# Transformer layer with contextual-position self-attention, cross-attention and feed-forward

A Trainium2 kernel in raw Bass, and a series of changes to it. Each change is traced through the code, then its result is given.

Self-attention runs 128 steps, one per head and pair of 128-row query tiles, while the keys, queries and values of the next head are projected one step at a time; eight prologue steps project head 0. TensorE fills the two PSUM buffers `ring[0]` and `ring[1]` in numbered slots, ScalarE empties them, and `slot_full` and `slot_out` count both sides. Logits go to the four banks of `Sc`; VectorE finds the row maxima and adds the position correction computed over a window of the last 176 keys, ScalarE takes the exponential, TensorE transposes the probabilities and multiplies them by `V`, and VectorE normalises the result. Cross-engine order inside a block is kept by counted semaphore waits, with `lo_done`, `hi_done` and `k_moved` ordering the split of keys and queries into high and low parts. `general_attention` holds a full-length path under a run-time flag, and `cross_and_ffn` finishes the layer.

## The inputs

The reference program's inputs, by name, type and shape:

~~~text
x: float32 [1, 2048, 256]
ctx_1024: float32 [1, 1601, 256]
L0_attn_Wq: float32 [256, 1024]
L0_attn_Wkv: float32 [256, 2048]
L0_attn_Wout: float32 [1024, 256]
L0_attn_b_out: float32 [256]
L0_attn_pos_emb: float32 [64, 64]
L0_xattn_Wq: float32 [256, 256]
L0_xattn_bq: float32 [256]
L0_xattn_Wk: float32 [256, 256]
L0_xattn_bk: float32 [256]
L0_xattn_Wv: float32 [256, 256]
L0_xattn_bv: float32 [256]
L0_xattn_Wo: float32 [256, 256]
L0_xattn_bo: float32 [256]
L0_ffn_U1: float32 [256, 64]
L0_ffn_V1: float32 [64, 1024]
L0_ffn_b1: float32 [1024]
L0_ffn_U2: float32 [1024, 64]
L0_ffn_V2: float32 [64, 256]
L0_ffn_b2: float32 [256]
~~~

## The kernel

This version passes the check below. Parts that the changes do not touch are left out, as marked.

~~~python
import concourse.bass as bass
from concourse import mybir
from contextlib import ExitStack
F32 = mybir.dt.float32
F32R = mybir.dt.float32r
I16 = mybir.dt.int16
I32 = mybir.dt.int32
ALU = mybir.AluOpType
ACT = mybir.ActivationFunctionType
AX = mybir.AxisListType
N, D = 2048, 256
H, C, T = 16, 64, 64
P = 128
NT = N // P
DC = D // P
BANK = 512
PAIRS = NT // 2
G = H * PAIRS
STEP = N // PAIRS
W = 176
BITS = 8
VW = C + 1
RND2 = 1.5 * 2.0 ** 24
TAIL = N - W
SATURATED = 2.0 * T - 3.0
SLOTS0 = 8 + 2 * PAIRS - 4
SLOTS = 10
LASTP = G - PAIRS
def wait_apart(eng, sem, value, waited):
    eng.wait_ge(sem, value)
    eng.sem_inc(waited, 1)
def slots_before(g, late):
    if late:
        return SLOTS0 + SLOTS * LASTP + 8 * (g - LASTP)
    return SLOTS0 + SLOTS * g
def attention(nc, A):
    x, Wq, Wkv, pos = A["x"], A["L0_attn_Wq"], A["L0_attn_Wkv"], A["L0_attn_pos_emb"]
    ident, attn, satmin, started, waited = A["ident"], A["attn"], A["satmin"], A["ident_ready"], A["waited"]
    with ExitStack() as ctx:
        def sb(name, shape, dt=F32):
            return ctx.enter_context(nc.sbuf_tensor(name, shape, dt))
        def pb(name, shape, dt=F32):
            return ctx.enter_context(nc.psum_tensor(name, shape, dt))
        def sem(name):
            return ctx.enter_context(nc.semaphore(name))
        xT = sb("xT", [P, DC, N])
        xv = sb("xv", [P, DC, 2 * P])
        wqk = sb("wqk", [P, DC, 2 * C])
        wv = sb("wv", [P, DC, C])
        q2 = sb("q2", [P, 2, N], F32R)
        k_hi = sb("k_hi", [P, 2, N], F32R)
        k_lo = sb("k_lo", [P, 2, N], F32R)
        stage = sb("stage", [P, STEP], F32R)
        V = sb("V", [P, 2, NT, VW])
        q_far = sb("q_far", [P, 2 * P], F32R)
        q_now = sb("q_now", [P, 2 * P], F32R)
        probs = sb("probs", [P, 2, N])
        probsT = sb("probsT", [P, 2, NT, P])
        posx = sb("posx", [P, T])
        table = sb("table", [P, T])
        table_hi = sb("table_hi", [P, T], F32R)
        table_lo = sb("table_lo", [P, T], F32R)
        tanh = sb("tanh", [P, 2, W])
        twoP = sb("twoP", [P, 2, W])
        cut = sb("cut", [P, 2, W])
        rnd = sb("rnd", [P, 2, W])
        flo = sb("flo", [P, 2, W])
        frac = sb("frac", [P, 2, W])
        dist = sb("dist", [P, 2, W], I16)
# ... lines 70 to 85 left out
        def E_of(i):
            return near[:, T * i:T * i + T]
        def win_of(i):
            return near[:, 2 * T + W * i:2 * T + W * (i + 1)]
# ... lines 90 to 92 left out
        xv_in = sem("xv_in")
        k_moved = sem("k_moved")
        far_in = sem("far_in")
        now_in = sem("now_in")
# ... lines 97 to 106 left out
        bank_full = sem("bank_full")
        exp_done = sem("exp_done")
        out_full = sem("out_full")
        dve_unit = sem("dve_unit")
        bias_ready = sem("bias_ready")
# ... lines 112 to 117 left out
        UNIT = 5
        CH = 8 + BITS + (BITS - 1) + 2
        @block.sync
        def _(sp):
# ... lines 122 to 124 left out
            def load_far(g):
                h, t = g // PAIRS, g % PAIRS
                sp.dma_start(q_far[:, :].bitcast(F32), q2[:, h % 2, bass.ds(t * 2 * P, 2 * P)].bitcast(F32)).then_inc(far_in, 16)
            def load_now(g):
                h, t = g // PAIRS, g % PAIRS
                sp.dma_start(q_now[:, :].bitcast(F32), q2[:, h % 2, bass.ds(t * 2 * P, 2 * P)].bitcast(F32)).then_inc(now_in, 16)
            def weights(h):
                sp.dma_start(wqk[:, :, 0:C],
                             Wq[:, bass.ds(h * C, C)].rearrange("(c p) n -> p c n", p=P)).then_inc(w_in, 16)
                sp.dma_start(wqk[:, :, C:2 * C],
                             Wkv[:, bass.ds(h * C, C)].rearrange("(c p) n -> p c n", p=P)).then_inc(w_in, 16)
                sp.dma_start(wv[:, :, :],
                             Wkv[:, bass.ds(H * C + h * C, C)].rearrange("(c p) n -> p c n", p=P)).then_inc(w_in, 16)
            def load_xv(s):
                sp.dma_start(xv[:, :, :], xT[:, :, bass.ds((s % PAIRS) * 2 * P, 2 * P)]).then_inc(xv_in, 16)
            def move_k(s):
                h, b = s // PAIRS, (s + 7) % PAIRS
                at = bass.ds(b * STEP, STEP)
                sp.dma_start(k_hi[0:C, h % 2, at].bitcast(F32), k_hi[C:P, h % 2, at].bitcast(F32)).then_inc(k_moved, 16)
                sp.dma_start(k_lo[0:C, h % 2, at].bitcast(F32), k_lo[C:P, h % 2, at].bitcast(F32)).then_inc(k_moved, 16)
                sp.dma_start(q2[C:P, h % 2, at].bitcast(F32), stage[0:C, :].bitcast(F32)).then_inc(k_moved, 16)
            weights(0)
            sp.wait_ge(slot_out, 8)
            load_xv(0)
            with sp.Fori(0, PAIRS) as s:
                wait_apart(sp, lo_done, s + 1, waited)
                move_k(s)
                wait_apart(sp, slot_full, s * 2 + 10, waited)
                load_xv(s + 1)
            weights(1)
            sp.wait_ge(k_moved, PAIRS * 48)
            load_far(0)
            load_now(0)
            sp.wait_ge(near_full, 1)
            load_far(1)
            def body(g, late=False, proj=True, far=True, now=True):
                base = slots_before(g, late)
                if far:
                    wait_apart(sp, near_full, g + 2, waited)
                    wait_apart(sp, k_moved, G * 48 if late else g * 48 + PAIRS * 48, waited)
                    load_far(g + 2)
                if proj:
                    wait_apart(sp, lo_done, g + (PAIRS + 1), waited)
                    move_k(g + PAIRS)
                    wait_apart(sp, slot_full, base + 6, waited)
                    load_xv(g + 1)
                if now:
                    wait_apart(sp, bank_full, g * 8 + 8, waited)
                    load_now(g + 1)
            with sp.Fori(0, LASTP // PAIRS - 1) as h:
                with sp.Fori(0, PAIRS) as t:
                    body(h * PAIRS + t)
                weights(h + 2)
            with sp.Fori(LASTP - PAIRS, LASTP) as g:
                body(g)
            with sp.Fori(LASTP, G - 2) as g:
                body(g, late=True, proj=False)
            body(G - 2, late=True, proj=False, far=False)
        @block.gpsimd
        def _(pool):
# ... lines 185 to 188 left out
            def body(c):
                pool.wait_ge(scanned, c * CH + CH)
                nc.gpsimd.tensor_tensor(prod[:, :, 1:W], frac[:, :, 1:W], z[:, 1, :, 1:W],
                                        ALU.mult).then_inc(prod_done, 1)
            with pool.Fori(0, G) as c:
                body(c)
        @block.scalar
        def _(act):
            for s in range(8):
                act.wait_ge(slot_full, s + 1)
                nc.scalar.activation(xT[:, s // 4, (s % 4) * BANK:(s % 4 + 1) * BANK], ring[s % 2][:, :],
                                     ACT.Copy).then_inc(slot_out, 1)
            act.wait_ge(consts, 1)
            act.wait_ge(dve_consts, 3)
            def project(s, base, k):
                h, b = s // PAIRS, (s + 7) % PAIRS
                act.wait_ge(slot_full, base + k + 1)
                at = bass.ds(b * STEP, STEP)
                nc.scalar.activation(q2[0:C, h % 2, at], ring[k % 2][0:C, 0:STEP], ACT.Copy, scale=C ** -0.5)
                nc.scalar.activation(k_hi[C:P, h % 2, at], ring[k % 2][C:P, 0:STEP], ACT.Copy)\
                    .then_inc(hi_done, 1)
                act.wait_ge(slot_full, base + k + 2)
                nc.scalar.activation(V[:, h % 2, bass.ds((s % PAIRS) * 2, 2), 0:C],
                                     ring[(k + 1) % 2][:, 0:2 * C].rearrange("p (t c) -> p t c", c=C),
                                     ACT.Copy).then_inc(slot_out, 2)
            def near_copy(c):
                act.wait_ge(near_full, c + 1)
                nc.scalar.activation(tanh[:, :, :],
                                     near[:, 2 * T:2 * T + 2 * W].rearrange("p (i w) -> p i w", w=W),
                                     ACT.Tanh, scale=0.5).then_inc(near_out, 1)
                nc.scalar.activation(z[:, 0, :, W - T:W],
                                     near[:, 0:2 * T].rearrange("p (i w) -> p i w", w=T),
                                     ACT.Copy).then_inc(near_out, 1)
            with act.Fori(0, PAIRS) as s:
                project(s, 8 + s * 2, 0)
            near_copy(0)
            act.wait_ge(scanned, 2)
            act.wait_ge(corr_done, 1)
            near_copy(1)
            def transposed(u, base, k):
                for s in range(4):
                    act.wait_ge(slot_full, base + k + s + 1)
                    nc.scalar.activation(probsT[:, u, 4 * s:4 * s + 4, :],
                                         ring[(k + s) % 2][:, :].rearrange("p (t q) -> p t q", q=P),
                                         ACT.Copy).then_inc(slot_out, 1)
            def exps(g, u):
                act.wait_ge(bias_ready, g * 2 + u + 1)
                for half in range(2):
                    cols = slice(half * 2 * BANK, (half + 1) * 2 * BANK)
                    nc.scalar.activation(probs[:, u, cols], Sc[:, cols], ACT.Exp,
                                         bias=nbias[:, u:u + 1]).then_inc(exp_done, 1)
            def body(g, late=False, first=False, proj=True, far=True):
                base = slots_before(g, late)
                k = 4
                if not first:
                    transposed(1, base, 0)
                exps(g, 0)
                if proj:
                    project(g + PAIRS, base, k)
                    k += 2
                transposed(0, base, k)
                exps(g, 1)
                if far:
                    act.wait_ge(corr_done, g + 2)
                    near_copy(g + 2)
            body(0, first=True)
            with act.Fori(1, LASTP) as g:
                body(g)
            with act.Fori(LASTP, G - 2) as g:
                body(g, late=True, proj=False)
            body(G - 2, late=True, proj=False, far=False)
            body(G - 1, late=True, proj=False, far=False)
            transposed(1, slots_before(G, True), 0)
        @block.tensor
        def _(pe):
            pe.wait_ge(started, 2)
            pe.wait_ge(x_in, 16)
            for s in range(8):
                if s >= 2:
                    pe.wait_ge(slot_out, s - 1)
                for j in range(4):
                    last = nc.tensor.transpose(ring[s % 2][:, j * P:(j + 1) * P],
                                               xs[:, (s % 4) * 4 + j, (s // 4) * P:(s // 4 + 1) * P],
                                               ident[:, :])
                last.then_inc(slot_full, 1)
            def project(s, base, k, weights_at):
                b = (s + 7) % PAIRS
                pe.wait_ge(w_in, weights_at)
                if k == 0:
                    wait_apart(pe, lo_done, s, waited)
                pe.wait_ge(slot_out, base + k - 1)
                for c in range(DC):
                    last = nc.tensor.matmul(ring[k % 2][:, 0:STEP], wqk[:, c, :],
                                            xT[:, c, bass.ds(b * STEP, STEP)],
                                            start=c == 0, stop=c == DC - 1)
                last.then_inc(slot_full, 1)
                pe.wait_ge(xv_in, s * 16 + 16)
                pe.wait_ge(slot_out, base + k)
                for i in range(2):
                    for c in range(DC):
                        last = nc.tensor.matmul(ring[(k + 1) % 2][:, i * C:(i + 1) * C],
                                                xv[:, c, i * P:(i + 1) * P], wv[:, c, :],
                                                start=c == 0, stop=c == DC - 1)
                last.then_inc(slot_full, 1)
            def window(c):
                h = c // PAIRS
                pe.wait_ge(far_in, c * 16 + 16)
                for i in range(2):
                    q = q_far[:, i * P:(i + 1) * P]
                    nc.tensor.matmul(E_of(i), q, table_hi[:, :], start=True, stop=False)
                    nc.tensor.matmul(E_of(i), q, table_lo[:, :], start=False, stop=True)
                    nc.tensor.matmul(win_of(i), q, k_hi[:, h % 2, TAIL:N], start=True, stop=False)
                    last = nc.tensor.matmul(win_of(i), q, k_lo[:, h % 2, TAIL:N], start=False, stop=True)
                last.then_inc(near_full, 1)
            pe.wait_ge(slot_out, 8)
            with pe.Fori(0, PAIRS) as s:
                project(s, 8 + s * 2, 0, 48)
            pe.wait_ge(tabled, 3)
            pe.wait_ge(k_moved, PAIRS * 48)
            window(0)
            pe.wait_ge(near_out, 2)
            window(1)
            BANKS = [0, 1, 3, 2]
            def logits(g, u, n):
                h, b = g // PAIRS, BANKS[n]
                for part, k in enumerate((k_hi, k_lo)):
                    last = nc.tensor.matmul(Sc[:, b * BANK:(b + 1) * BANK], q_now[:, u * P:(u + 1) * P],
                                            k[:, h % 2, b * BANK:(b + 1) * BANK],
                                            start=part == 0, stop=part == 1)
                last.then_inc(bank_full, 1)
            def transposes(u, base, k, s):
                pe.wait_ge(slot_out, base + k + s - 1)
                for j in range(4):
                    last = nc.tensor.transpose(ring[(k + s) % 2][:, j * P:(j + 1) * P],
                                               probs[:, u, (4 * s + j) * P:(4 * s + j + 1) * P], ident[:, :])
                last.then_inc(slot_full, 1)
            def outputs(g, u, base, k, wait_read=True):
                h = g // PAIRS
                if wait_read:
                    pe.wait_ge(out_read, g * 2 + u)
                for t in range(NT):
                    if t % 4 == 0:
                        pe.wait_ge(slot_out, base + k + t // 4 + 1)
                    last = nc.tensor.matmul(out[:, 0:VW], probsT[:, u, t, :], V[:, h % 2, t, :],
                                            start=t == 0, stop=t == NT - 1)
                last.then_inc(out_full, 1)
            def body(g, late=False, first=False, proj=True, far=True):
                base = slots_before(g, late)
                k = 4
                pe.wait_ge(now_in, g * 16 + 16)
                wait_apart(pe, k_moved, (g // PAIRS) * (PAIRS * 48) + PAIRS * 48, waited)
                for n in range(4):
                    if not first and n in (0, 2):
                        wait_apart(pe, exp_done, g * 4 - 1 + n // 2, waited)
                    logits(g, 0, n)
                    if not first:
                        transposes(1, base, 0, n)
                if not first:
                    outputs(g - 1, 1, base, 0)
                if proj:
                    project(g + PAIRS, base, k, (g // PAIRS) * 48 + 96)
                    k += 2
                for n in range(4):
                    if n in (0, 2):
                        wait_apart(pe, exp_done, g * 4 + 1 + n // 2, waited)
                    logits(g, 1, n)
                    if n == 0:
                        pe.wait_ge(exp_done, g * 4 + 2)
                        if proj:
                            wait_apart(pe, lo_done, g + (PAIRS + 1), waited)
                    transposes(0, base, k, n)
                outputs(g, 0, base, k, wait_read=not first)
                if far:
                    pe.wait_ge(near_out, g * 2 + 4)
                    window(g + 2)
            body(0, first=True)
            with pe.Fori(1, LASTP) as g:
                body(g)
            with pe.Fori(LASTP, G - 2) as g:
                body(g, late=True, proj=False)
            body(G - 2, late=True, proj=False, far=False)
            body(G - 1, late=True, proj=False, far=False)
            base = slots_before(G, True)
            pe.wait_ge(exp_done, 4 * G)
            for s in range(4):
                transposes(1, base, 0, s)
            outputs(G - 1, 1, base, 0)
        @block.vector
        def _(dve):
# ... lines 378 to 392 left out
            def after(c, n):
                wait_apart(dve, scanned, c * CH + n, waited)
            def scan_positions(c):
                dve.wait_ge(near_out, c * 2 + 1)
                for i in range(2):
                    nc.vector.tensor_tensor_scan(twoP[:, i, ::-1], tanh[:, i, ::-1], ones[:, :], -1.0,
                                                 ALU.add, ALU.add).then_inc(scanned, 1)
# ... lines 400 to 407 left out
            def scan_floors(c):
                after(c, 4)
                for i in range(2):
                    nc.vector.tensor_tensor_scan(flo[:, i, ::-1], twos[:, :], rnd[:, i, ::-1], RND2 - 2.0,
                                                 ALU.add, ALU.min).then_inc(scanned, 1)
            def fractions(c):
                after(c, 6)
                nc.vector.scalar_tensor_tensor(frac[:, :, :], flo[:, :, :], RND2, cut[:, :, :],
                                               ALU.subtract, ALU.subtract).then_inc(scanned, 1)
            def distances(c):
                nc.vector.tensor_tensor(dist[:, :, :], ramp[:, :, :], flo[:, :, :],
                                        ALU.subtract).then_inc(scanned, 1)
            def masks(c):
                after(c, 8)
                for b in reversed(range(BITS)):
                    nc.vector.tensor_scalar(mask[:, b, :, :], dist[:, :, :], 2 << b, None,
                                            ALU.bitwise_and).then_inc(scanned, 1)
            def shift(c, b):
                after(c, 8 + BITS + BITS - 1 - b)
                if b == 7:
                    wait_apart(dve, near_out, c * 2 + 2, waited)
                k = W - (1 << b)
                nc.vector.copy_predicated(z[:, 0, :, 0:k], mask[:, b, :, 0:k],
                                          z[:, 0, :, 1 << b:W]).then_inc(scanned, 1)
            def slopes(c):
                after(c, CH - 2)
                nc.vector.tensor_tensor(z[:, 1, :, 1:W], z[:, 0, :, 0:W - 1], z[:, 0, :, 1:W],
                                        ALU.subtract).then_inc(scanned, 1)
# ... lines 436 to 442 left out
            def corrections(c):
                dve.wait_ge(prod_done, c + 1)
                nc.vector.scalar_tensor_tensor(corr[:, :, 1:W], prod[:, :, 1:W], -0.5, z[:, 0, :, 1:W],
                                               ALU.mult, ALU.add).then_inc(corr_done, 1)
            def bank_max(g, u, n, b):
                dve.wait_ge(bank_full, g * 8 + (u * 4 + n + 1))
                nc.vector.tensor_reduce(mx[:, u, b:b + 1], Sc[:, b * BANK:(b + 1) * BANK], AX.X,
                                        ALU.max).then_inc(dve_unit, 1)
            def add_window(g, u):
                dve.wait_ge(bank_full, g * 8 + (u * 4 + 3))
                dve.wait_ge(corr_done, g + 1)
                nc.vector.tensor_tensor(Sc[:, TAIL + 1:N], Sc[:, TAIL + 1:N], corr[:, u, 1:W],
                                        ALU.add).then_inc(dve_unit, 1)
            def window_max(g, u):
                dve.wait_ge(dve_unit, (g * 2 + u) * UNIT + 3)
                bank_max(g, u, 2, 3)
            def bias(g, u):
                dve.wait_ge(dve_unit, (g * 2 + u) * UNIT + UNIT)
                nc.vector.tensor_reduce(nbias[:, u:u + 1], mx[:, u, :], AX.X, ALU.max,
                                        negate=True).then_inc(bias_ready, 1)
            def normalise(g, u):
                h, t = g // PAIRS, g % PAIRS
                dve.wait_ge(out_full, g * 2 + u + 1)
                nc.vector.reciprocal(rsum[:, u:u + 1], out[:, C:VW]).then_inc(rsum_done, 1)
                dve.wait_ge(rsum_done, g * 2 + u + 1)
                nc.vector.tensor_scalar(attn[:, t * 2 + u, bass.ds(h * C, C)], out[:, 0:C], rsum[:, u:u + 1],
                                        None, ALU.mult).then_inc(out_read, 1)
            def rests(s, par):
                h, b = s // PAIRS, (s + 7) % PAIRS
                at = bass.ds(b * STEP, STEP)
                wait_apart(dve, hi_done, s + 1, waited)
                wait_apart(dve, k_moved, s * 48, waited)
                nc.vector.scalar_tensor_tensor(stage[0:C, :], ring[par][0:C, 0:STEP], C ** -0.5,
                                               q2[0:C, h % 2, at].bitcast(F32), ALU.mult, ALU.subtract)
                nc.vector.tensor_tensor(k_lo[C:P, h % 2, at], ring[par][C:P, 0:STEP],
                                        k_hi[C:P, h % 2, at].bitcast(F32), ALU.subtract).then_inc(lo_done, 1)
            def body(g, first=False, chain=True, proj=True):
                c = g + 1
                if chain:
                    scan_positions(c)
                bank_max(g, 0, 0, 0)
                if chain:
                    round_positions(c)
                bank_max(g, 0, 1, 1)
                if chain:
                    scan_floors(c)
                add_window(g, 0)
                if chain:
                    fractions(c)
                    distances(c)
                window_max(g, 0)
                bank_max(g, 0, 3, 2)
                bias(g, 0)
                if chain:
                    masks(c)
                    for b in (7, 6, 5):
                        shift(c, b)
                if not first:
                    normalise(g - 1, 1)
                if chain:
                    shift(c, 4)
                if proj:
                    rests(g + PAIRS, 0)
                bank_max(g, 1, 0, 0)
                if chain:
                    shift(c, 3)
                bank_max(g, 1, 1, 1)
                if chain:
                    shift(c, 2)
                add_window(g, 1)
                if chain:
                    shift(c, 1)
                window_max(g, 1)
                if chain:
                    slopes(c)
                bank_max(g, 1, 3, 2)
                if chain:
                    last_shift(c)
                bias(g, 1)
                if chain:
                    corrections(c)
                normalise(g, 0)
            with dve.Fori(0, PAIRS) as s:
                rests(s, 0)
            dve.wait_ge(ramped, 2)
            scan_positions(0)
            round_positions(0)
            scan_floors(0)
            fractions(0)
            distances(0)
            masks(0)
            for b in (7, 6, 5, 4, 3, 2, 1):
                shift(0, b)
            slopes(0)
            last_shift(0)
            corrections(0)
            body(0, first=True)
            with dve.Fori(1, LASTP) as g:
                body(g)
            with dve.Fori(LASTP, G - 1) as g:
                body(g, proj=False)
            body(G - 1, chain=False, proj=False)
            normalise(G - 1, 1)
def general_attention(nc, A):
    x, Wq, Wkv, pos = A["x"], A["L0_attn_Wq"], A["L0_attn_Wkv"], A["L0_attn_pos_emb"]
    ident, attn, satmin, waited = A["ident"], A["attn"], A["satmin"], A["waited"]
    with ExitStack() as ctx:
        def sb(name, shape, dt=F32):
            return ctx.enter_context(nc.sbuf_tensor("all_" + name, shape, dt))
        def pb(name, shape, dt=F32):
            return ctx.enter_context(nc.psum_tensor("all_" + name, shape, dt))
        def sem(name):
            return ctx.enter_context(nc.semaphore("all_" + name))
# ... lines 556 to 565 left out
        V = sb("V", [P, NT, VW])
# ... lines 567 to 601 left out
        bias_ready = sem("bias_ready")
        exp_done = sem("exp_done")
        out_full = sem("out_full")
        rsum_done = sem("rsum_done")
        out_read = sem("out_read")
        X_SLOTS = 8
        PROJ = 2 * (N // BANK) + PAIRS
        HEAD = PROJ + 4 * NT
        STEPS = 6
        PIECES = 2 * (T - 1)
        block = ctx.enter_context(nc.Block())
        def needed(eng):
            eng.wait_ge(flag_ready, 1)
            return eng.value_load(flag[0:1, 0:1], min_val=0, max_val=1)
        @block.sync
        def _(sp):
            with sp.If(needed(sp) > 0):
# ... lines 619 to 625 left out
                sp.wait_ge(slot_out, X_SLOTS)
                with sp.Fori(0, H) as h:
                    wait_apart(sp, slot_full, h * HEAD + X_SLOTS, waited)
                    for dst, src, lo in ((wq, Wq, 0), (wk, Wkv, 0), (wv, Wkv, H * C)):
# ... lines 630 to 635 left out
        def _(act):
            with act.If(needed(act) > 0):
                def empty(n, par, dst, src, **kw):
                    act.wait_ge(slot_full, n + 1)
                    nc.scalar.activation(dst, src, ACT.Copy, **kw).then_inc(slot_out, 1)
                act.wait_ge(consts, 2)
                for s in range(X_SLOTS):
                    half, c = s // 4, s % 4 // 2
                    at = half * N // 2 + s % 2 * BANK
                    empty(s, s % 2, xT[:, c, at:at + BANK], ring[s % 2][:, :])
                with act.Fori(0, H) as h:
                    base = h * HEAD + X_SLOTS
                    for b in range(N // BANK):
# ... lines 649 to 652 left out
                    for s in range(PAIRS):
                        empty(base + (8 + s), s % 2, V[:, 2 * s:2 * s + 2, 0:C],
                              ring[s % 2][:, 0:2 * C].rearrange("p (t c) -> p t c", c=C))
                    with act.Fori(0, NT) as t:
                        u = h * NT + t
                        act.wait_ge(slot_out, h * HEAD + t * 4 + (X_SLOTS + PROJ))
# ... lines 659 to 663 left out
                        nc.scalar.activation(probs[:, :], enc[:, :], ACT.Exp, bias=nbias[:, 0:1])\
                            .then_inc(exp_done, 1)
                        for s in range(4):
                            empty(h * HEAD + t * 4 + (X_SLOTS + PROJ + s), s % 2, probsT[:, 4 * s:4 * s + 4, :],
                                  ring[s % 2][:, :].rearrange("p (t q) -> p t q", q=P))
        @block.tensor
        def _(pe):
            pe.wait_ge(sat_done, 1)
            nc.tensor.transpose(out[0:1, 0:P], satrow[:, 0:1], ident[:, :]).then_inc(sat_turned, 1)
            with pe.If(needed(pe) > 0):
# ... lines 674 to 683 left out
                pe.wait_ge(consts, 4)
                with pe.Fori(0, H) as h:
                    base = h * HEAD + X_SLOTS
                    wait_apart(pe, w_in, h * 48 + 48, waited)
# ... lines 688 to 695 left out
                    for s in range(PAIRS):
# ... lines 697 to 703 left out
                        last.then_inc(slot_full, 1)
                    with pe.Fori(0, NT) as t:
                        u = h * NT + t
                        wait_apart(pe, q_ready, u + 1, waited)
# ... lines 708 to 710 left out
                        nc.tensor.matmul(tab[:, 0:T], q_now[:, :], table[:, :], start=True, stop=True)\
                            .then_inc(logits_full, 1)
                        wait_apart(pe, exp_done, u + 1, waited)
                        for s in range(4):
                            wait_apart(pe, slot_out, h * HEAD + t * 4 + (X_SLOTS + PROJ + s - 1), waited)
# ... lines 716 to 721 left out
                        for k in range(NT):
                            last = nc.tensor.matmul(out[:, 0:VW], probsT[:, k, :], V[:, k, :],
                                                    start=k == 0, stop=k == NT - 1)
                        last.then_inc(out_full, 1)
        @block.gpsimd
        def _(pool):
            with pool.If(needed(pool) > 0):
                nc.gpsimd.memset(V[:, :, C:VW], 1.0).then_inc(consts, 1)
        @block.vector
        def _(dve):
# ... lines 732 to 736 left out
            with dve.If(needed(dve) > 0):
# ... lines 738 to 743 left out
                def after(u, n):
                    wait_apart(dve, stepped, u * STEPS + n, waited)
                with dve.Fori(0, H) as h:
                    with dve.Fori(0, NT) as t:
                        u = h * NT + t
                        wait_apart(dve, tanh_done, u + 1, waited)
# ... lines 750 to 762 left out
                        after(u, 5)
                        with dve.Fori(0, T - 1) as p:
                            at = u * PIECES + p * 2
                            nc.vector.tensor_scalar(piece[:, :], rem[:, :], 0.0, 2.0, ALU.max, ALU.min)\
# ... lines 767 to 774 left out
                        nc.vector.tensor_reduce(nbias[:, :], enc[:, :], AX.X, ALU.max, negate=True)\
                            .then_inc(bias_ready, 1)
                        wait_apart(dve, out_full, u + 1, waited)
                        nc.vector.reciprocal(rsum[:, :], out[:, C:VW]).then_inc(rsum_done, 1)
                        wait_apart(dve, rsum_done, u + 1, waited)
                        nc.vector.tensor_scalar(attn[:, t, bass.ds(h * C, C)], out[:, 0:C], rsum[:, 0:1],
                                                None, ALU.mult).then_inc(out_read, 1)
def cross_and_ffn(nc, A, out):
    with ExitStack() as ctx:
        def sb(name, shape, dt=F32):
            return ctx.enter_context(nc.sbuf_tensor(name, shape, dt))
        def pb(name, shape, dt=F32):
            return ctx.enter_context(nc.psum_tensor(name, shape, dt))
        def sem(name):
            return ctx.enter_context(nc.semaphore(name))
        ident, attn, started, waited = A["ident"], A["attn"], A["ident_ready"], A["waited"]
        M = A["ctx_1024"].shape[1]
        MT = (M + P - 1) // P
        MR = M - (MT - 1) * P
        MB = [(b * BANK, min(BANK, M - b * BANK)) for b in range((M + BANK - 1) // BANK)]
        KI = H * C // P
        R, FF = A["L0_ffn_U1"].shape[1], A["L0_ffn_V1"].shape[1]
        FC = FF // P
        EPS = 1e-5
# ... lines 799 to 827 left out
        QT = sb("QT", [P, DC, P])
# ... lines 829 to 862 left out
        bias_ready = sem("bias_ready2")
        exp_done = sem("exp_done2")
        acc_full = sem("acc_full")
        rs_done = sem("rs_done")
# ... lines 867 to 878 left out
        ORDER = [("cnT", "Z"), ("atT0", "X"), ("atT1", "X"), ("x2T", "Z"), ("prT0", "Y"), ("prT1", "Y"),
                 ("pT", "Z"), ("prT2", "Y"), ("prT3", "Y"), ("h0", "Z"), ("h1", "Z"), ("x1T", "X"),
                 ("qT", "Z"), ("QT", "X")]
        MISC = [("Wo", "Z"), ("Wout", "X"), ("V2", "Z")]
        NORM = [("x2", "Z"), ("x1", "X"), ("x3", "Z")]
        def numbered(order, stages):
            return {name: k for k, name in enumerate(n for n, s in order if s in stages)}
        def stages_of(t):
            if isinstance(t, int):
                return "X" if t < 0 else "XY" if t == 0 else "YZ" if t == NT - 1 else "XYZ"
            return "XYZ"
        VSLOTS = [(0, 1), (1, 1)] + [(2 * k, 2) for k in range(1, MT // 2)] + [(MT - 1, 1)]
        CTX_SLOTS = 4 * len(MB) + len(VSLOTS)
        def at_iteration(order, t, before):
            n = {s: len([1 for _, q in order if q == s]) for s in "XYZ"}
            if isinstance(t, int) and t <= 0:
                return before + (n["X"] if t == 0 else 0)
            return before + 2 * n["X"] + n["Y"] + (n["X"] + n["Y"] + n["Z"]) * (t - 1)
        def end_of(order, before):
            n = {s: len([1 for _, q in order if q == s]) for s in "XYZ"}
            return at_iteration(order, NT - 1, before) + n["Y"] + n["Z"]
        block = ctx.enter_context(nc.Block())
        @block.sync
        def _(sp):
# ... lines 903 to 920 left out
            def load(t):
                sp.dma_start(at[:, :], attn[:, t, :]).then_inc(at_in, 16)
                sp.dma_start(xin[:, :], A["x"][0, bass.ds(t * P, P), :]).then_inc(xin_in, 16)
            def store(t):
                wait_apart(sp, res_done, t + 1, waited)
                sp.dma_start(out[0, bass.ds(t * P, P), :], res[:, :]).then_inc(stored, 16)
            load(0)
            def reload(t):
                a1 = numbered(ORDER, stages_of(t))["atT1"]
                wait_apart(sp, slot_full, at_iteration(ORDER, t, CTX_SLOTS) + a1 + 1, waited)
                wait_apart(sp, xb_done, t + 2, waited)
                load(t + 2)
            reload(-1)
            reload(0)
            with sp.Fori(1, NT - 2) as t:
                reload(t)
                store(t - 1)
# ... lines 938 to 942 left out
        def _(pool):
# ... lines 944 to 957 left out
            def input_residual(t):
                pool.wait_ge(xin_in, t * 16 + 16)
                if not (isinstance(t, int) and t == 0):
                    pool.wait_ge(misc_read, at_iteration(MISC, t - 2, 0)
                                 + numbered(MISC, stages_of(t - 2))["Wout"] + 1)
                nc.gpsimd.tensor_tensor(xb[:, :], xin[:, :], b_out[:, :], ALU.add).then_inc(xb_done, 1)
# ... lines 964 to 979 left out
            body(0, Z=False)
            with pool.Fori(1, NT - 1) as t:
                body(t)
            body(NT - 1, X=False)
# ... lines 984 to 989 left out
        def _(act):
            act.wait_ge(const2, 3)
            act.wait_ge(loaded, 18 * 16)
            def empty(n, dst, src, func=ACT.Copy, par=None, **kw):
                act.wait_ge(slot_full, n + 1)
                nc.scalar.activation(dst, src(ring[par]), func, **kw).then_inc(slot_out, 1)
# ... lines 996 to 1009 left out
            def body(t, stages):
                s = numbered(ORDER, stages)
                base = at_iteration(ORDER, t, CTX_SLOTS) if stages != "Z" else end_of(ORDER, CTX_SLOTS)
                def out_of(name, dst, src, func=ACT.Copy, **kw):
                    empty(base + s[name], dst, src, func, par=s[name] % 2, **kw)
                def chunks(r):
                    return r[:, 0:DC * P].rearrange("p (c q) -> p c q", q=P)
                def quad(r):
                    return r[:, :].rearrange("p (c q) -> p c q", q=P)
# ... lines 1019 to 1025 left out
                if "Y" in stages:
                    act.wait_ge(bias_ready, t + 1)
                    nc.scalar.activation(pr[:, :], Sc[:, 0:M], ACT.Exp, bias=nbias[:, 0:1]).then_inc(exp_done, 1)
                    for j in range(2):
                        out_of(f"prT{j}", prT[:, 4 * j:4 * j + 4, :], quad)
# ... lines 1031 to 1049 left out
            body(0, "XY")
            with act.Fori(1, NT - 1) as t:
                body(t, "XYZ")
            body(NT - 1, "YZ")
            body(NT, "Z")
        @block.tensor
        def _(pe):
            pe.wait_ge(ctx_in, 32)
            n = 0
            def done(last):
                last.then_inc(slot_full, 1)
# ... lines 1061 to 1091 left out
            def body(t, stages):
# ... lines 1093 to 1096 left out
                def slot(name):
                    pe.wait_ge(slot_out, base + s[name] - 1)
                    return ring[s[name] % 2]
                def into_misc(name):
                    if isinstance(mbase, int) and mbase + m[name] == 0:
                        return
                    pe.wait_ge(misc_read, mbase + m[name])
                def filled(name):
                    pe.wait_ge(slot_out, base + s[name] + 1)
                def two_transposes(name, src):
                    r = slot(name)
                    for c in range(DC):
                        last = nc.tensor.transpose(r[:, c * P:(c + 1) * P], src[:, c * P:(c + 1) * P], ident[:, :])
                    done(last)
                def scores(b):
                    lo, w = MB[b]
                    for c in range(DC):
                        last = nc.tensor.matmul(Sc[:, lo:lo + w], QT[:, c, :], K2T[:, c, lo:lo + w],
                                                start=c == 0, stop=c == DC - 1)
                    last.then_inc(s_full, 1)
                def four_transposes(name, src, first, count=4, last_rows=P):
                    r = slot(name)
                    for j in range(count):
                        lo = (first + j) * P
                        w = last_rows if j == count - 1 else P
                        last = nc.tensor.transpose(r[0:w, j * P:(j + 1) * P], src[:, lo:lo + w], ident[:, :])
                    done(last)
                X, Y, Z = (q in stages for q in "XYZ")
# ... lines 1125 to 1127 left out
                if Y:
                    if not (isinstance(t, int) and t == 0):
                        pe.wait_ge(exp_done, t)
                    pe.wait_ge(slot_out, base)
                    scores(0)
# ... lines 1133 to 1158 left out
                if Y:
                    pe.wait_ge(exp_done, t + 1)
                    four_transposes("prT0", pr, 0)
                    four_transposes("prT1", pr, 4)
# ... lines 1163 to 1181 left out
                if Y:
                    filled("prT3")
                    if not (isinstance(t, int) and t == 0):
                        pe.wait_ge(cn_done, t)
                    for k in range(MT):
# ... lines 1187 to 1214 left out
            body(0, "XY")
            with pe.Fori(1, NT - 1) as t:
                body(t, "XYZ")
            body(NT - 1, "YZ")
            body(NT, "Z")
        @block.vector
        def _(dve):
# ... lines 1222 to 1228 left out
            def scaled(k, which, y, dst, signal):
                dve.wait_ge(rstd_done, k + 1)
                nc.vector.tensor_scalar(dst[:, :], y[:, :], mv[:, which, 0:1], rstd[:, which:which + 1],
                                        ALU.subtract, ALU.mult).then_inc(signal, 1)
            def body(t, stages):
                X, Y, Z = (q in stages for q in "XYZ")
# ... lines 1235 to 1252 left out
                if X:
                    dve.wait_ge(xb_done, t + 2)
                    norm(base + s["x1"], base + s["x1"], 0, y1, xb[:, :], x1, x1_done)
                    if not (isinstance(t, int) and t < 0):
                        dve.wait_ge(x1b_done, t + 1)
                    scaled(base + s["x1"], 0, y1, x1, x1_done)
# ... lines 1259 to 1264 left out
                if Z:
                    dve.wait_ge(x2b_done, t)
                    norm(base + s["x3"], base + s["x3"], 2, y3, x2b[:, :], res, res_done)
                    if not (isinstance(t, int) and t == 1):
                        dve.wait_ge(stored, (t - 1) * 16)
                    scaled(base + s["x3"], 2, y3, res, res_done)
            def bank_max(b):
                lo, w = MB[b]
                nc.vector.tensor_reduce(mx[:, b:b + 1], Sc[:, lo:lo + w], AX.X, ALU.max).then_inc(maxed, 1)
# ... lines 1274 to 1276 left out
            body(1, "XYZ")
            with dve.Fori(2, NT - 1) as t:
                body(t, "XYZ")
            body(NT - 1, "YZ")
            body(NT, "Z")
def layer(nc, A, out):
    ctx = ExitStack()
    with ctx:
        def sb(name, shape, dt=F32):
            return ctx.enter_context(nc.sbuf_tensor(name, shape, dt))
# ... lines 1287 to 1289 left out
        A["waited"] = ctx.enter_context(nc.semaphore("waited"))
        A["ident_ready"] = ident_ready = ctx.enter_context(nc.semaphore("ident_ready"))
        with nc.Block() as block:
            @block.gpsimd
            def _(pool):
                nc.gpsimd.memset(ident[:, :], 0.0).then_inc(ident_ready, 1)
                pool.wait_ge(ident_ready, 1)
                nc.gpsimd.affine_select(out=ident[:, :], in_=ident[:, :], compare_op=ALU.not_equal, fill=1.0,
                                        base=0, pattern=[[-1, P]], channel_multiplier=1).then_inc(ident_ready, 1)
# ... lines 1299 to 1301 left out
_INS = ["x", "ctx_1024", "L0_attn_Wq", "L0_attn_Wkv", "L0_attn_Wout", "L0_attn_b_out", "L0_attn_pos_emb",
        "L0_xattn_Wq", "L0_xattn_bq", "L0_xattn_Wk", "L0_xattn_bk", "L0_xattn_Wv", "L0_xattn_bv", "L0_xattn_Wo",
        "L0_xattn_bo", "L0_ffn_U1", "L0_ffn_V1", "L0_ffn_b1", "L0_ffn_U2", "L0_ffn_V2", "L0_ffn_b2"]
def kernel(**inputs):
# ... lines 1306 to 1311 left out
    for name in _INS:
        a = _np.ascontiguousarray(inputs[name])
        arrays[f"in_{name}_dram"] = a
        args[name] = nc.dram_tensor(f"in_{name}_dram", a.shape, _mybir.dt.from_np(a.dtype), kind="ExternalInput").ap()
    out = nc.dram_tensor("out_0_dram", (1, N, D), _mybir.dt.float32, kind="ExternalOutput").ap()
# ... lines 1317 to 1320 left out
~~~

## The check

Each version is built for the chip and then run in the instruction-level simulator with its race detector on. The run must end, and the outputs must be finite and agree with the reference within bounds. A version can fail by a data race (a PSUM bank conflict among them), a semaphore race, a deadlock, NaN or inf, wrong values, a read of memory that it has not written, or a refusal by the build. The simulator fills memory that was never written with NaN and refuses most reads of bytes that still belong to an earlier tile.

## Change 1, to the kernel above

~~~diff
--- before.py
+++ after.py
@@ -207,6 +207,8 @@
                 nc.scalar.activation(q2[0:C, h % 2, at], ring[k % 2][0:C, 0:STEP], ACT.Copy, scale=C ** -0.5)
                 nc.scalar.activation(k_hi[C:P, h % 2, at], ring[k % 2][C:P, 0:STEP], ACT.Copy)\
                     .then_inc(hi_done, 1)
+            def values(s, base, k):
+                h = s // PAIRS
                 act.wait_ge(slot_full, base + k + 2)
                 nc.scalar.activation(V[:, h % 2, bass.ds((s % PAIRS) * 2, 2), 0:C],
                                      ring[(k + 1) % 2][:, 0:2 * C].rearrange("p (t c) -> p t c", c=C),
@@ -221,6 +223,7 @@
                                      ACT.Copy).then_inc(near_out, 1)
             with act.Fori(0, PAIRS) as s:
                 project(s, 8 + s * 2, 0)
+                values(s, 8 + s * 2, 0)
             near_copy(0)
             act.wait_ge(scanned, 2)
             act.wait_ge(corr_done, 1)
@@ -242,9 +245,13 @@
                 k = 4
                 if not first:
                     transposed(1, base, 0)
+                if proj:
+                    project(g + PAIRS, base, k)
                 exps(g, 0)
                 if proj:
-                    project(g + PAIRS, base, k)
+                    if not first:
+                        act.wait_ge(out_full, g * 2)
+                    values(g + PAIRS, base, k)
                     k += 2
                 transposed(0, base, k)
                 exps(g, 1)
@@ -274,7 +281,7 @@
             def project(s, base, k, weights_at):
                 b = (s + 7) % PAIRS
                 pe.wait_ge(w_in, weights_at)
-                if k == 0:
+                if k == 0 and not isinstance(s, int):
                     wait_apart(pe, lo_done, s, waited)
                 pe.wait_ge(slot_out, base + k - 1)
                 for c in range(DC):
@@ -301,7 +308,8 @@
                     last = nc.tensor.matmul(win_of(i), q, k_lo[:, h % 2, TAIL:N], start=False, stop=True)
                 last.then_inc(near_full, 1)
             pe.wait_ge(slot_out, 8)
-            with pe.Fori(0, PAIRS) as s:
+            project(0, 8, 0, 48)
+            with pe.Fori(1, PAIRS) as s:
                 project(s, 8 + s * 2, 0, 48)
             pe.wait_ge(tabled, 3)
             pe.wait_ge(k_moved, PAIRS * 48)
@@ -343,8 +351,6 @@
                     logits(g, 0, n)
                     if not first:
                         transposes(1, base, 0, n)
-                if not first:
-                    outputs(g - 1, 1, base, 0)
                 if proj:
                     project(g + PAIRS, base, k, (g // PAIRS) * 48 + 96)
                     k += 2
@@ -471,7 +477,8 @@
                 h, b = s // PAIRS, (s + 7) % PAIRS
                 at = bass.ds(b * STEP, STEP)
                 wait_apart(dve, hi_done, s + 1, waited)
-                wait_apart(dve, k_moved, s * 48, waited)
+                if not isinstance(s, int) or s > 0:
+                    wait_apart(dve, k_moved, s * 48, waited)
                 nc.vector.scalar_tensor_tensor(stage[0:C, :], ring[par][0:C, 0:STEP], C ** -0.5,
                                                q2[0:C, h % 2, at].bitcast(F32), ALU.mult, ALU.subtract)
                 nc.vector.tensor_tensor(k_lo[C:P, h % 2, at], ring[par][C:P, 0:STEP],
@@ -493,6 +500,8 @@
                 window_max(g, 0)
                 bank_max(g, 0, 3, 2)
                 bias(g, 0)
+                if proj:
+                    rests(g + PAIRS, 0)
                 if chain:
                     masks(c)
                     for b in (7, 6, 5):
@@ -501,8 +510,6 @@
                     normalise(g - 1, 1)
                 if chain:
                     shift(c, 4)
-                if proj:
-                    rests(g + PAIRS, 0)
                 bank_max(g, 1, 0, 0)
                 if chain:
                     shift(c, 3)
@@ -522,7 +529,8 @@
                 if chain:
                     corrections(c)
                 normalise(g, 0)
-            with dve.Fori(0, PAIRS) as s:
+            rests(0, 0)
+            with dve.Fori(1, PAIRS) as s:
                 rests(s, 0)
             dve.wait_ge(ramped, 2)
             scan_positions(0)
~~~

The change splits ScalarE's `project` into `project` and `values`, issues `project` before `exps(g, 0)`, moves `rests` earlier, peels the first prologue step, and drops the `outputs(g - 1, 1, base, 0)` call from TensorE's `body`. Two things are to be checked: whether `rests` has read `ring[0]` before a transpose refills it, and whether `out_full` reaches every count that `values`' guard and `normalise` wait for.

In each body with `proj` set, `rests(g + PAIRS, 0)` reads slot base+4 in `ring[0]`, and the next fill of that buffer is `transposes(0, base, k, n)` with k = 6, n = 0. TensorE issues `wait_apart(pe, lo_done, g + (PAIRS + 1), waited)` in front of it, and this `rests` makes increment g+9 of `lo_done`. The read comes first.

`out_full` gains 1 per `outputs` call. Body 0 makes one call, for (0, 0), and body 1 no longer makes the one for (0, 1), so the count stays 1. In body 1 ScalarE empties slots 30 to 33, taking `slot_out` to 34, runs `project` and `exps(1, 0)`, and stops at `act.wait_ge(out_full, g * 2)`, which asks for 2.

TensorE fills slots 34 and 35, then its first transpose into slot 36 needs `slot_out` at 35. That count comes from `values`, behind ScalarE's guard; the next `out_full` comes from `outputs(1, 0, ...)`, behind these transposes. Neither engine moves. All outputs for u = 1 but the last would also be missing, but the stall is met first.

Verdict: it deadlocks.

Result: the version deadlocked.

~~~text
DeadlockException: Deadlock detected!
simulate(): machine quiescent with 19 timeline(s) still parked — deadlock:
  Core 0: PE waits for ACT, ACT waits for PE.
  The program has branches, so an instruction said to be still to come may never run.
  Core 0: PE is stuck at I-1127 (Matmult, kernel.py:330): slot_out (Sem114) is 34 and must be >= 35. ACT I-552 (Activation, kernel.py:234) adds 1 on each pass of its loop, and ACT is stuck in that loop at I-605; 36 more instructions would add to it.
  Core 0: ACT is stuck at I-605 
~~~

## Change 2, to the kernel above

~~~diff
--- before.py
+++ after.py
@@ -207,6 +207,8 @@
                 nc.scalar.activation(q2[0:C, h % 2, at], ring[k % 2][0:C, 0:STEP], ACT.Copy, scale=C ** -0.5)
                 nc.scalar.activation(k_hi[C:P, h % 2, at], ring[k % 2][C:P, 0:STEP], ACT.Copy)\
                     .then_inc(hi_done, 1)
+            def values(s, base, k):
+                h = s // PAIRS
                 act.wait_ge(slot_full, base + k + 2)
                 nc.scalar.activation(V[:, h % 2, bass.ds((s % PAIRS) * 2, 2), 0:C],
                                      ring[(k + 1) % 2][:, 0:2 * C].rearrange("p (t c) -> p t c", c=C),
@@ -221,6 +223,7 @@
                                      ACT.Copy).then_inc(near_out, 1)
             with act.Fori(0, PAIRS) as s:
                 project(s, 8 + s * 2, 0)
+                values(s, 8 + s * 2, 0)
             near_copy(0)
             act.wait_ge(scanned, 2)
             act.wait_ge(corr_done, 1)
@@ -242,9 +245,13 @@
                 k = 4
                 if not first:
                     transposed(1, base, 0)
+                if proj:
+                    project(g + PAIRS, base, k)
                 exps(g, 0)
                 if proj:
-                    project(g + PAIRS, base, k)
+                    if not first:
+                        act.wait_ge(out_full, g * 2)
+                    values(g + PAIRS, base, k)
                     k += 2
                 transposed(0, base, k)
                 exps(g, 1)
@@ -274,7 +281,7 @@
             def project(s, base, k, weights_at):
                 b = (s + 7) % PAIRS
                 pe.wait_ge(w_in, weights_at)
-                if k == 0:
+                if k == 0 and not isinstance(s, int):
                     wait_apart(pe, lo_done, s, waited)
                 pe.wait_ge(slot_out, base + k - 1)
                 for c in range(DC):
@@ -301,7 +308,8 @@
                     last = nc.tensor.matmul(win_of(i), q, k_lo[:, h % 2, TAIL:N], start=False, stop=True)
                 last.then_inc(near_full, 1)
             pe.wait_ge(slot_out, 8)
-            with pe.Fori(0, PAIRS) as s:
+            project(0, 8, 0, 48)
+            with pe.Fori(1, PAIRS) as s:
                 project(s, 8 + s * 2, 0, 48)
             pe.wait_ge(tabled, 3)
             pe.wait_ge(k_moved, PAIRS * 48)
@@ -343,11 +351,11 @@
                     logits(g, 0, n)
                     if not first:
                         transposes(1, base, 0, n)
-                if not first:
-                    outputs(g - 1, 1, base, 0)
                 if proj:
                     project(g + PAIRS, base, k, (g // PAIRS) * 48 + 96)
                     k += 2
+                if not first:
+                    outputs(g - 1, 1, base, 0)
                 for n in range(4):
                     if n in (0, 2):
                         wait_apart(pe, exp_done, g * 4 + 1 + n // 2, waited)
@@ -471,7 +479,8 @@
                 h, b = s // PAIRS, (s + 7) % PAIRS
                 at = bass.ds(b * STEP, STEP)
                 wait_apart(dve, hi_done, s + 1, waited)
-                wait_apart(dve, k_moved, s * 48, waited)
+                if not isinstance(s, int) or s > 0:
+                    wait_apart(dve, k_moved, s * 48, waited)
                 nc.vector.scalar_tensor_tensor(stage[0:C, :], ring[par][0:C, 0:STEP], C ** -0.5,
                                                q2[0:C, h % 2, at].bitcast(F32), ALU.mult, ALU.subtract)
                 nc.vector.tensor_tensor(k_lo[C:P, h % 2, at], ring[par][C:P, 0:STEP],
@@ -493,6 +502,8 @@
                 window_max(g, 0)
                 bank_max(g, 0, 3, 2)
                 bias(g, 0)
+                if proj:
+                    rests(g + PAIRS, 0)
                 if chain:
                     masks(c)
                     for b in (7, 6, 5):
@@ -501,8 +512,6 @@
                     normalise(g - 1, 1)
                 if chain:
                     shift(c, 4)
-                if proj:
-                    rests(g + PAIRS, 0)
                 bank_max(g, 1, 0, 0)
                 if chain:
                     shift(c, 3)
@@ -522,7 +531,8 @@
                 if chain:
                     corrections(c)
                 normalise(g, 0)
-            with dve.Fori(0, PAIRS) as s:
+            rests(0, 0)
+            with dve.Fori(1, PAIRS) as s:
                 rests(s, 0)
             dve.wait_ge(ramped, 2)
             scan_positions(0)
~~~

The change splits ScalarE's `project` into `project` and `values`, issues `project` before `exps(g, 0)`, moves `rests` earlier, peels the first prologue step, and places `outputs(g - 1, 1, base, 0)` after TensorE's `project`. Two things are to be checked: whether `values` overwrites `V` only after `outputs(g - 1, 1, base, 0)` has read it, and whether the waits on `out_full`, `slot_out` and `hi_done` form no cycle.

`values(g + PAIRS, base, k)` writes half (g//8 + 1) % 2 of `V`; `outputs(g - 1, 1, base, 0)` reads half ((g - 1)//8) % 2. They coincide when g is a multiple of 8. At g = 8 the guard asks for `out_full` at 16, and the sixteenth `outputs` call is the one for (7, 1). Its increment sits on its last matmul, and the Trainium skill, "TensorE: Matmul & The Clock Gate", states that matmuls complete in program order, so all its reads are over. At g = 0 half 1 has had no reader, so no guard is needed. `project` rewrites the same half of `k_hi` after `slot_full` reaches base+5, which TensorE signals behind every `logits(g - 1, ...)` call.

For g ≥ 1 that `outputs` call needs `slot_out` up to base+4, which `transposed(1, base, 0)` supplies first in ScalarE's body, and `out_read` at 2g-1, from `normalise(g - 1, 0)` in VectorE's preceding body. TensorE's `project` before it asks for base+3 and base+4. `hi_done` comes ahead of `exps(g, 0)`, so `rests` follows `bias(g, 0)` freely. Then `values` lifts `slot_out` to base+6, and the first transpose asks for base+5. None of these waits leads back to itself.

Verdict: it passes the check.

Result: the version passed the check.

## Change 3, to the kernel above

~~~diff
--- before.py
+++ after.py
@@ -348,16 +348,19 @@
                 if proj:
                     project(g + PAIRS, base, k, (g // PAIRS) * 48 + 96)
                     k += 2
+                if not first:
+                    outputs(g - 1, 1, base, 0)
+                wait_apart(pe, exp_done, g * 4 + 1, waited)
+                logits(g, 1, 0)
                 for n in range(4):
-                    if n in (0, 2):
-                        wait_apart(pe, exp_done, g * 4 + 1 + n // 2, waited)
-                    logits(g, 1, n)
                     if n == 0:
+                        logits(g, 1, 1)
                         pe.wait_ge(exp_done, g * 4 + 2)
                         if proj:
                             wait_apart(pe, lo_done, g + (PAIRS + 1), waited)
+                    elif n < 3:
+                        logits(g, 1, n + 1)
                     transposes(0, base, k, n)
-                outputs(g, 0, base, k, wait_read=not first)
                 if far:
                     pe.wait_ge(near_out, g * 2 + 4)
                     window(g + 2)
~~~

The change adds an `outputs(g - 1, 1, base, 0)` call after TensorE's `project`, issues `logits(g, 1, n)` for n = 1 to 3 one step earlier against `transposes`, and removes the `outputs(g, 0, base, k, ...)` call. Two things are to be checked: whether each `logits(g, 1, n)` writes its `Sc` bank only after `exps(g, 0)` has read it, and whether `out_full` and `out_read` match one `outputs` per `normalise`.

`exps(g, 0)` reads columns 0:1024 of `Sc` (banks 0 and 1), then 1024:2048 (banks 2 and 3), bringing `exp_done` to 4g+1 and 4g+2. With `BANKS = [0, 1, 3, 2]`, `logits(g, 1, 0)` and `logits(g, 1, 1)` write banks 0 and 1 behind the wait for 4g+1. The other two, at n = 1 and n = 2, come after `pe.wait_ge(exp_done, g * 4 + 2)`. Every bank has been read before it is rewritten.

Body 0 has first=True, so both `outputs(g - 1, 1, base, 0)` calls are skipped, and `outputs(0, 0, ...)` is gone: `out_full` stays 0. VectorE ends its body 0 in `normalise(0, 0)`, which waits for `out_full` at 1. TensorE enters body 1 and reaches the original `outputs(0, 1, base, 0)`, whose `pe.wait_ge(out_read, g * 2 + u)` asks for 1. `out_read` is 0, because its first increment is the last instruction of `normalise(0, 0)`; `out_full` is 0, because its first increment is behind TensorE's wait. The circle is closed.

The added call would also compute (g-1, 1) twice and (g, 0) never, but TensorE stops at the first call.

Verdict: it deadlocks.

Result: the version deadlocked.

~~~text
DeadlockException: Deadlock detected!
simulate(): machine quiescent with 10 timeline(s) still parked — deadlock:
  Core 0: DVE waits for PE, PE waits for DVE.
  The program has branches, so an instruction said to be still to come may never run.
  Core 0: DVE is stuck at I-2042 (Reciprocal, kernel.py:469): out_full (Sem121) is 0 and must be >= 1. PE I-1168 (Matmult, kernel.py:332) would add 1, but comes 34 instructions after I-1045, where PE is stuck; 8 more instructions would add to it.
  Core 0: PE is stuck at I-1045 (EventSemaphore, just before kernel.py:332): out_read (Sem125) is 0 and must be >= 1. DVE I-2044 (TensorScalarPtr, kernel.py:471) would add 1, but comes 1 instruction after I-2042, where DVE is stuck; 7 more instructions would add to it.
[cut]
~~~
